# A change to a kernel

A Trainium2 kernel in raw Bass for eight cores. Each change is traced through the code before it is run; then its result is given, and at the end why.

## The inputs

From the reference program:

~~~python
kernel_name = 'mk_vit_tower_cls_d4_tok_img1024_r4_60f518'
~~~

The reference program's inputs, by name, type and shape, before any split over the cores:

~~~text
x: float32 [4, 5, 128, 128]
cls_tok: float32 [1, 1, 256]
L0_tok_W: float32 [320, 256]
L0_tok_gamma: float32 [256]
L0_attn_WQ: float32 [1024, 256]
L0_attn_bQ: float32 [1024]
L0_attn_WK: float32 [1024, 256]
L0_attn_bK: float32 [1024]
L0_attn_WV: float32 [1024, 256]
L0_attn_bV: float32 [1024]
L0_attn_WO: float32 [256, 1024]
L0_attn_bO: float32 [256]
L0_attn_Wg: float32 [1024, 256]
L0_attn_bg: float32 [1024]
L0_attn_alpha_logit: float32 [16, 64]
L0_attn_ln_gamma: float32 [256]
L0_attn_ln_beta: float32 [256]
L0_ffn_w1_shared: float32 [256, 1024]
L0_ffn_w2_shared: float32 [1024, 256]
L0_ffn_w1_routed: float32 [8, 256, 1024]
L0_ffn_w2_routed: float32 [8, 1024, 256]
L0_ffn_w_router: float32 [256, 8]
L1_attn_W_qkv: float32 [3072, 256]
L1_attn_b_qkv: float32 [3072]
L1_attn_W_o: float32 [256, 1024]
L1_attn_b_o: float32 [256]
L1_ffn_Wg: float32 [16, 256]
L1_ffn_W1: float32 [16, 256, 256]
L1_ffn_b1: float32 [16, 256]
L1_ffn_W2: float32 [16, 256, 256]
L1_ffn_b2: float32 [16, 256]
L1_ffn_W3: float32 [16, 256, 256]
L1_ffn_b3: float32 [16, 256]
L2_attn_Wq: float32 [256, 256]
L2_attn_Wk: float32 [256, 256]
L2_attn_Wv: float32 [256, 256]
L2_ffn_classifier_weight: float32 [40, 256]
L2_ffn_e_score_correction_bias: float32 [40]
L2_ffn_gate_up_proj: float32 [40, 256, 256]
L2_ffn_down_proj: float32 [32, 256, 128]
L3_attn_W_in: float32 [256, 1024]
L3_attn_W_delta: float32 [512, 512]
L3_attn_b_delta: float32 [512]
L3_attn_W_B: float32 [512, 16]
L3_attn_W_C: float32 [512, 16]
L3_attn_A_log: float32 [512, 16]
L3_attn_D_param: float32 [512]
L3_attn_W_out: float32 [512, 256]
L3_ffn_gate_w: float32 [8, 256]
L3_ffn_gate_b: float32 [8]
L3_ffn_w1: float32 [8, 1024, 256]
L3_ffn_b1: float32 [8, 1024]
L3_ffn_w2: float32 [8, 256, 1024]
L3_ffn_b2: float32 [8, 256]
~~~

## The kernel

This version passes the check below. Parts that the changes do not touch are left out, as marked.

~~~python
from contextlib import ExitStack
import numpy as np
import concourse.bass as bass
from concourse import mybir
P = 128
D = 256
C = D // P
CORES = 8
B = 4
N = 257
T = N + 1
OWN = 130
# ... lines 13 to 22 left out
H4 = 4
QUADS = 4
HP = 8
A0_W = 4 * C * P + D + 4 + P
A1_W = 3 * C * P + D + 3 + P
# ... lines 28 to 38 stand in the diff
        self.dn_parts = 1 if gated else self.groups
        self.bank_slots = 4 if width <= OWN else 2
        self.route_bank = 4 if gated else 6
# ... lines 42 to 51 stand in the diff
        table[n] = (at, at + w)
        at += w
    return table, at
CONSTS, CONST_W = columns(("ident", P), ("mean", P), ("headones", P), ("expo", NEXP), ("expo_r", NEXP), ("causal", SCW),
                          ("hide_key", 2 * P), ("hide_query", 2 * P), ("unpad", 2 * 64), ("block16", QUADS * 16), ("k_one", 1), ("first", C * OWN), ("carry", 1), ("late", 1))
# ... lines 57 to 59 left out
LOADS = [("a0", n, A0_W) for n in range(HP)] + FFNS[0].loads()
# ... lines 61 to 63 left out
PLACE = {(what, which): k for k, (what, which, _) in enumerate(LOADS)}
# ... lines 65 to 70 left out
def build(nc, dram, out):
    f32 = mybir.dt.float32
    fr = mybir.dt.float32r
# ... lines 74 to 76 left out
    AX = mybir.AxisListType
    ctx = ExitStack()
    with ctx:
        def sb(name, shape, dtype=f32):
            return ctx.enter_context(nc.sbuf_tensor(name, shape, dtype))
        sems = {}
        def sem(name):
            if name not in sems:
                assert len(sems) < 157, sorted(sems)
                sems[name] = ctx.enter_context(nc.semaphore(name))
            return sems[name]
        HT = sb("HT", [P, C, T])
        HO = sb("HO", [P, C, OWN])
        XN = sb("XN", [P, C, T])
        XN2 = sb("XN2", [P, C, T])
        XC = sb("XC", [P, C, T])
# ... lines 93 to 102 left out
        cwt = sb("cwt", [P, T])
        ring = sb("ring", [P, RING, RING_W])
        region = (nc.sbuf_base + 31) // 32 * 32
        class Arena:
            def __init__(self, at):
                self.at = at
            def take(self, name, *shape, dtype=f32, rows=P):
                t = nc.alloc_sbuf_tensor_at(name, [P] + list(shape), dtype, offset=region + 4 * self.at)
                self.at += (int(np.prod(shape)) + 7) // 8 * 8
                assert region + 4 * self.at <= nc.sbuf_usable_end, (name, self.at)
                return t[tuple([slice(0, rows)] + [slice(None)] * len(shape))]
        ps = ctx.enter_context(nc.psum_tensor("ps", [P, 8, BANK], f32))
        def const(name):
            a, b = CONSTS[name]
            return consts[:, a:b]
# ... lines 118 to 123 left out
        def over(row, n):
            return row.unsqueeze(1).broadcast_to([row.shape[0], n, row.shape[1]])
        def raw(what, which=0):
            k = PLACE[what, which]
            return ring[:, k % RING, 0:LOADS[k][2]]
        def loaded(eng, what, which=0):
# ... lines 130 to 133 left out
        def keep_clock(pe, n, x=ident, bank=7):
            for _ in range(n):
                pe.matmul(ps[:, bank, 0:P], x, x, start=True, stop=True)
        class Norm:
            count = high_count = 0
            def __init__(self, src, dst, ready, w=T, scale=1.0, eps=0, gamma=None, hi=None):
                self.src, self.dst, self.ready, self.parts = src, dst, ready, list(enumerate(parts(w)))
                self.scale, self.eps, self.gamma, self.hi = scale, eps, gamma, hi
                self.n, self.first_high = Norm.count + 1, Norm.high_count + 1
                Norm.count += len(self.parts)
                Norm.high_count += len(self.parts) * (hi is not None)
            def done(self, i=-1):
                return sem("ln_out"), self.n + i % len(self.parts)
# ... lines 147 to 196 left out
        def split3(pe, out, w, x, first, last):
            for n, (i, j) in enumerate(((0, 0), (0, 1), (1, 0))):
                mm = pe.matmul(out, w[i], x[j], start=(first and n == 0), stop=(last and n == 2))
            return mm
# ... lines 201 to 210 left out
        ar = Arena(floor)
# ... lines 212 to 247 left out
        ar = Arena(floor)
# ... lines 249 to 266 left out
        def a0_pe(pe):
# ... lines 268 to 270 left out
            def project(n):
# ... lines 272 to 300 left out
            def scores(n):
                pe.wait_ge(sem("a0_prep"), n + 1)
                pe.wait_ge(sem("a0_prepg"), n + 1)
                def block(r0, r1, c0, lhs, rhs):
                    for h in range(2):
                        rows = slice(64 * h, 64 * h + 64)
# ... lines 307 to 324 left out
            def mix(n):
                pe.wait_ge(sem("pair_vsb"), n + 1)
                if n == HP - 1:
                    keep_clock(pe, 10)
                pe.wait_ge(sem("pair_added"), n + 1)
                pe.matmul(ps[:, 3, 0:1], const("headones"), lastp[:, n % 2:n % 2 + 1], start=True, stop=True).then_inc(sem("a0_last"), 1)
                for h in range(2):
                    pe.wait_ge(sem("a0_at"), 2 * n + h + 1)
                    o, v = ps[64 * h:64 * h + 64, 6, :], vt0[n % 2][:, :, 64 * h:64 * h + 64]
                    pe.matmul(o[:, 0:N], v[:, 0, :], at0[h][:, 0:SC0], start=True, stop=False)
                    mm = pe.matmul(o[:, P:N], v[:, 1, :], at0[h][:, SC0:SCW], start=False, stop=True)
                mm.then_inc(sem("pair_o"), 1)
# ... lines 337 to 510 left out
        class Layer:
            steps = preset = 0
            all = []
            def __init__(self, f, src, ready):
# ... lines 515 to 526 left out
                self.cw_dram = nc.dram_tensor(f"{self.p}_rows", (f.rows, w), f32, kind="Internal").ap()
                self.slots = f.ahead + 1
                self.place(Arena(floor))
            def sem(self, n):
                return sem(f"ff_{n}")
# ... lines 532 to 542 left out
            def wait(self, eng, n, v):
                if v > 0:
                    eng.wait_ge(*self.at(n, v))
            def done(self):
                return self.at("added", self.total("added"))
# ... lines 548 to 552 left out
            def logits_pe(self, pe):
                f = self.f
                pe.wait_ge(sem("wr_in"), 16)
                pe.wait_ge(*self.norm.done())
                for j, t0 in enumerate(self.tiles):
                    for k in range(C):
                        mm = pe.matmul(ps[:, f.route_bank, j * 40:j * 40 + f.experts], XN[:, k, t0:t0 + P], self.wr[:, k, :], start=(k == 0), stop=(k == C - 1))
                mm.then_inc(self.sem("logits"), 1)
            def turn(self, pe):
                self.wait(pe, "cw", 1)
# ... lines 563 to 575 stand in the diff
                        self.wait(eng, f"rows{i}", 16)
                        return tile[:, u - a, :]
            def hidden(self, pe, u, g):
                f, w = self.f, self.f.width
                if f.split:
                    self.wait(pe, "wu", f.groups * u + g + 1)
# ... lines 582 to 613 left out
            def high_up(self, act, u, g):
                src, load = self.src("up", u)
                loaded(act, *load)
                if u >= self.slots:
                    self.wait(act, "hps", self.f.groups * (u - self.slots) + g + 1)
                act.copy(self.up_piece(self.wu[u % self.slots][0], g), self.up_piece(src, g)).then_inc(self.sem("wuhi"), 1)
            def low_up(self, dve, u, g):
                src, _ = self.src("up", u)
                hi, lo = (self.up_piece(x, g) for x in self.wu[u % self.slots])
                self.wait(dve, "wuhi", u * self.f.groups + g + 1)
                dve.tensor_tensor(lo, self.up_piece(src, g), hi.bitcast(f32), ALU.subtract).then_inc(self.sem("wu"), 1)
            def high_dn(self, act, u, g):
# ... lines 626 to 628 left out
                self.wait(act, "out", u + 1 - len(self.wd))
                act.copy(self.dn_piece(self.wd[s][0], g), self.dn_piece(src, g)).then_inc(self.sem("wdhi"), 1)
            def low_dn(self, dve, u, g):
                src, _ = self.src("dn", u)
                hi, lo = (self.dn_piece(x, g) for x in self.wd[u % len(self.wd)])
                self.wait(dve, "wdhi", u * self.f.dn_parts + g + 1)
                dve.tensor_tensor(lo, self.dn_piece(src, g), hi.bitcast(f32), ALU.subtract).then_inc(self.sem("wd"), 1)
# ... lines 636 to 663 left out
            def top(self, dve, k, e, v, r):
# ... lines 665 to 678 left out
            def route_act(self, act):
# ... lines 680 to 683 left out
                if self.p == "f1":
                    self.wait(act, "logits", 1)
                    act.activation(self.lg[:, :, 0:e], self.logits(), ACT.Exp, scale=-1.0).then_inc(self.sem("prob"), 1)
            def route_dve(self, dve):
# ... lines 688 to 690 left out
                scale = spread(red[:, 2, :], e)
                chosen, value = r[:, :, 0:e], v[:, :, 0:e]
                self.wait(dve, "logits", 1)
                if self.p in ("f0", "f2"):
                    yield from st(dve, dve.tensor_reduce(red[:, 0, :], logits, AX.X, ALU.max))
                    dve.tensor_tensor(self.lg[:, :, 0:e], logits, spread(red[:, 0, :], e), ALU.subtract).then_inc(self.sem("shifted"), 1)
# ... lines 697 to 699 left out
                if self.p == "f0":
# ... lines 701 to 705 left out
                    last = dve.tensor_tensor(x[:, :, 1:e + 1], x[:, :, 1:e + 1], scale, ALU.mult)
                if self.p == "f1":
# ... lines 708 to 718 left out
                    last = dve.scalar_tensor_tensor(x[:, :, 0:e], x[:, :, 0:e], 2.5, scale, ALU.mult, ALU.mult)
# ... lines 720 to 728 left out
                if self.p == "f3":
                    yield from st(dve, dve.tensor_tensor(value, logits, over(vec("gate_b"), nt), ALU.add))
                    yield from self.top(dve, 1, e, v, r)
                    last = dve.tensor_tensor(x[:, :, 0:e], chosen, value, ALU.not_equal)
                last.then_inc(self.sem("cw"), 1)
            def turned(self, dve):
                f = self.f
                self.wait(dve, "cwps", 1)
                dve.tensor_copy(self.cwt, ps[0:f.rows, f.route_bank + 1, 0:f.width]).then_inc(self.sem("cwt"), 1)
        class Gated(Layer):
            def place(self, ar):
# ... lines 740 to 774 stand in the diff
                            self.wait(pe, "sig", G - 2)
                            self.wait(pe, "raw", G - 2)
                            self.hidden(pe, s, g).then_inc(self.sem("hps"), 1)
                        if (s, g) == self.turn_at:
# ... lines 779 to 782 left out
            def output(self, pe, o):
                f, w = self.f, self.f.width
                self.wait(pe, "wd", o + 1)
                self.wait(pe, "hid", o + 1)
                if o == 0:
                    self.wait(pe, "cwt", 1)
                if self.p == "f1" and o == 0:
                    for d in range(C):
                        pe.matmul(ps[:, 4 + d, 0:w], vec("f1_b2")[0:16, d * P:(d + 1) * P], self.cwt, start=True, stop=False)
# ... lines 792 to 798 stand in the diff
                f, w = self.f, self.f.width
# ... lines 800 to 813 stand in the diff
                            self.wait(act, "raw", G - 1)
                            bias = vec("f1_b1")[:, s * f.mt + g:s * f.mt + g + 1] if self.p == "f1" else 0.0
# ... lines 816 to 846 stand in the diff
                            self.wait(dve, "hid", s - len(self.prod) + 1)
                            x, q = self.bank(G, 1), self.prod[s % len(self.prod)][:, g, :]
                            if self.p == "f1":
                                ins = dve.scalar_tensor_tensor(q, x, vec("f1_b3")[:, s * f.mt + g:s * f.mt + g + 1], self.sig[G % 2], ALU.add, ALU.mult)
# ... lines 851 to 883 stand in the diff
                al = Arena(weights_at)
                if f.split:
                    self.wu, self.wd = ([[al.take(f"{p}{n}{s}{x}", 2048, dtype=fr) for x in ("hi", "lo")] for s in range(2)] for n in ("wu", "wd"))
                    self.hid = [[ar.take(f"{p}hid{s}{x}", f.mt, w, dtype=fr) for x in ("hi", "lo")] for s in (1, 0)][::-1]
# ... lines 888 to 895 left out
            def bank(self, G, i):
# ... lines 897 to 907 left out
            def pe(self, pe):
                f, w = self.f, self.f.width
                self.norm.pe(pe)
                pe.wait_ge(*(self.norm.high() if f.split else self.norm.done()))
                def unit_hidden(u):
                    for g in range(f.groups):
                        G = u * f.groups + g
# ... lines 915 to 918 left out
                def outputs(u):
                    bank = self.out_bank(u)
                    if u == 1:
                        self.wait(pe, "cwt", 1)
                    self.wait(pe, "taken", u - 1)
                    if not f.split:
                        loaded(pe, "f3_dn", u)
                    for d in range(C):
                        if u == 0 and d == 1:
                            self.turn(pe)
                        for m in range(f.mt):
                            col, first, last = m * D + d * P, m == 0, m == f.mt - 1
                            out = ps[:, bank + d, 0:w]
                            if d == 0 and m % 2 == 0:
                                G = u * f.groups + m // 2 + 1
                                if f.split:
                                    self.wait(pe, "wd", G)
                                    self.wait(pe, "hid", G)
# ... lines 937 to 950 left out
            def act(self, act):
# ... lines 952 to 955 left out
                for u in range(f.units):
                    for g in range(f.groups):
                        G = u * f.groups + g
                        self.wait(act, "hps", G + 1)
                        if f.split:
                            self.wait(act, "hid", G - 2)
                            act.activation(self.raw[G % 3], self.bank_pair(G), ACT.Silu).then_inc(self.sem("sig"), 1)
                        else:
                            self.wait(act, "out", u - 1)
                            for i in range(2):
                                m = 2 * g + i
                                ins = act.activation(self.hid[u % 2][0][:, m, :], self.bank(G, i), ACT.Relu,
                                                     bias=vec("f3_b1")[:, u * f.mt + m:u * f.mt + m + 1])
                            ins.then_inc(self.sem("sig"), 1)
                        if f.split and u + 1 < f.units:
# ... lines 971 to 980 stand in the diff
            def dve(self, dve):
                f, w = self.f, self.f.width
                self.tokens_dve(dve)
                route = self.route_dve(dve)
# ... lines 985 to 987 left out
                def scale(u):
# ... lines 989 to 997 left out
                    ins.then_inc(self.sem("taken"), 1)
                    if u == f.units - 1:
                        self.wait(dve, "taken", u + 1)
                        self.wait(dve, "added", u)
                        dve.tensor_tensor(self.h[:, :, 0:w], self.h[:, :, 0:w], o, ALU.add).then_inc(self.sem("added"), 1)
                for u in range(f.units):
# ... lines 1004 to 1007 left out
                    for g in range(f.groups):
                        G = u * f.groups + g
                        hid = self.hid[u % 2]
                        if f.split:
# ... lines 1012 to 1014 left out
                            hi, lo = (x[:, 2 * g:2 * g + 2, :] for x in hid)
                            dve.tensor_copy(hi, r).then_inc(self.sem("hi"), 1)
# ... lines 1017 to 1023 left out
                        if f.split:
                            self.low_dn(dve, u, g)
                            self.wait(dve, "hi", G + 1)
                            dve.tensor_tensor(lo, r, hi.bitcast(f32), ALU.subtract).then_inc(self.sem("hid"), 1)
# ... lines 1028 to 1035 left out
            def pool(self, pool):
                w = self.f.width
                for u in range(self.f.units - 1):
                    self.wait(pool, "added", u)
                    self.wait(pool, "taken", u + 1)
                    pool.tensor_tensor(self.h[:, :, 0:w], self.h[:, :, 0:w], self.scaled[u % 2], ALU.add).then_inc(self.sem("added"), 1)
        f0 = Plain(FFNS[0], HT, h_a0)
        n1 = Norm(HT, XN2, f0.done(), scale=1.0 + RMS_EPS, eps=2, hi=xs[0])
        ar = Arena(attn)
# ... lines 1045 to 1054 left out
        def a1_pe(pe):
            n1.pe(pe)
            pe.wait_ge(*n1.high())
            def project(n):
# ... lines 1059 to 1085 left out
            def mix(n):
                pe.wait_ge(sem("pair_added"), HP + 1 + n + 1)
                if n == HP - 1:
                    keep_clock(pe, 7)
                pe.wait_ge(sem("a1_vs"), n + 1)
                for h in range(2):
                    o = ps[64 * h:64 * h + 64, 6, :]
                    pe.matmul(o[:, 0:N], vs1[:, 0, 64 * h:64 * h + 64], at1[h][:, 0:SC0], start=True, stop=False)
                    mm = pe.matmul(o[:, P:N], vs1[:, 1, 64 * h:64 * h + 64], at1[h][:, SC0:SCW], start=False, stop=True)
                mm.then_inc(sem("pair_o"), 1)
# ... lines 1096 to 1113 left out
        def a1_act(act):
# ... lines 1115 to 1119 left out
            def take(n):
                w = raw("a1", n)
                act.wait_ge(sem("a1_proj"), n + 1)
                act.activation(q1[n % 2], ps[:, 0, 0:N], ACT.Identity, bias=w[:, 1024:1025])
                act.activation(k1[n % 2], ps[:, 1, 0:N], ACT.Identity, bias=w[:, 1025:1026]).then_inc(sem("pair_qk"), 1)
            def exps(n):
                for h in range(2):
                    act.wait_ge(sem("a1_max"), 2 * n + h + 1)
                    for i, (a, b, c) in enumerate(((0, SC0, 0), (SC0, SCW, T))):
                        e = act.activation(at1[h][:, a:b], ps[:, 4 + h, c:c + b - a], ACT.Exp, bias=nmax1[:, h, i:i + 1], accum_out=sum1[:, h, i:i + 1])
                    e.then_inc(sem("a1_exp"), 1)
# ... lines 1131 to 1145 left out
        def a1_dve(dve):
# ... lines 1147 to 1169 left out
            def hide(n):
                dve.wait_ge(sem("pair_s"), 2 * HP + 2 * n + 2)
                for h in range(2):
                    dve.tensor_reduce(nmax1[:, h, 0:1], ps[:, 4 + h, 0:SC0], AX.X, ALU.max, negate=True)
                    dve.tensor_reduce(nmax1[:, h, 1:2], ps[:, 4 + h, T:T + SC1], AX.X, ALU.max, negate=True).then_inc(sem("a1_max"), 1)
            def values(n):
                dve.wait_ge(sem("pair_vsb"), HP + n + 1)
                dve.wait_ge(sem("a1_exp"), 2 * n + 2)
                dve.reciprocal(rs1, sum1).then_inc(sem("a1_rs"), 1)
# ... lines 1179 to 1183 left out
            def take(n):
                dve.wait_ge(sem("pair_o"), HP + n + 1)
                dve.tensor_copy(og1[:, 0:N - 1], ps[:, 6, 0:N - 1])
                dve.tensor_tensor(og1[:, N - 1:N], ps[:, 6, N - 1:N], vl1[:, n % 2:n % 2 + 1], ALU.add).then_inc(sem("pair_og"), 1)
# ... lines 1188 to 1210 left out
        f1 = Gated(FFNS[1], HT, h_a1)
        n2 = Norm(HT, XN, f1.done())
        ar = Arena(floor)
        HEADS = H4 * QUADS
        HALVES, UNITS2 = 2 * QUADS, 4 * QUADS
        q2, k2 = ([ar.take(f"{x}{j}", N) for j in range(QUADS)] for x in ("q2", "k2"))
        vt2, vr2 = ar.take("vt2", 2, HEADS, 32), ar.take("vr2", HEADS, 32, rows=HEADS)
        qlx2, kl2 = ar.take("qlx2", QUADS, H4, 32), ar.take("kl2", QUADS, HEADS)
        nmx2, ml2 = ar.take("nmx2", QUADS, 2, H4, 32), ar.take("ml2", QUADS)
# ... lines 1220 to 1232 stand in the diff
            wv = lambda k: raw("a2v")[:, k * D:(k + 1) * D]
            def values():
                loaded(pe, "a2v")
                for t in range(2):
                    for k in range(C):
# ... lines 1238 to 1241 left out
            def project(j):
                b = 4 + 2 * (j % 2)
                loaded(pe, "a2")
                if j >= 2:
                    pe.wait_ge(sem("a2_qk"), j - 1)
                for i in range(2):
                    for k in range(C):
# ... lines 1249 to 1274 stand in the diff
            def last_keys():
                pe.wait_ge(sem("a2_qm"), QUADS)
                for j in range(QUADS):
                    mm = pe.matmul(ps[0:HEADS, 7, 0:N], kl2[:, j], q2[j], start=(j == 0), stop=(j == QUADS - 1))
                mm.then_inc(sem("a2_lps"), 1)
            def unit(u):
# ... lines 1281 to 1342 stand in the diff
                b = 4 + 2 * (j % 2)
                act.wait_ge(sem("a2_proj"), 2 * j + 1)
                act.activation(q2[j], ps[:, b, 0:N], ACT.Copy, scale=QS)
                act.wait_ge(sem("a2_proj"), 2 * j + 2)
                act.activation(k2[j], ps[:, b + 1, 0:N], ACT.Identity, bias=const("k_one")).then_inc(sem("a2_qk"), 1)
            def exps(u):
# ... lines 1349 to 1359 stand in the diff
            for j in range(QUADS):
# ... lines 1361 to 1376 stand in the diff
                dve.wait_ge(sem("a2_vps"), 1)
                dve.wait_ge(sem("a2_zero"), 4)
                for t in range(2):
                    dve.tensor_copy(vt2[:, t, :, 0:ONE], ps[:, 0, t * D:(t + 1) * D].rearrange("p (h x) -> p h x", x=16))
                own_head = ident[0:HEADS, 0:HEADS]
                dve.tensor_copy(vr2[:, :, ONE], own_head)
                dve.tensor_tensor(vr2[:, :, 0:ONE], ps[0:HEADS, 1, 0:D].rearrange("p (h x) -> p h x", x=16), spread(own_head, 16), ALU.mult).then_inc(sem("a2_vsb"), 1)
            def last_token(j):
                dve.wait_ge(sem("a2_qk"), j + 1)
# ... lines 1386 to 1394 stand in the diff
                dve.scalar_tensor_tensor(q2[j][:, N - 1:N], const("k_one"), ml2[:, j:j + 1], q2[j][:, N - 1:N], ALU.mult, ALU.add)
# ... lines 1396 to 1427 stand in the diff
            pool.memset(vt2[:, :, :, ONE:32], 0.0).then_inc(sem("a2_zero"), 1)
            pool.wait_ge(sem("a2_zero"), 1)
            pool.memset(vt2[:, :, :, ONE], 1.0).then_inc(sem("a2_zero"), 1)
            pool.memset(vr2, 0.0).then_inc(sem("a2_zero"), 1)
            pool.memset(nmx2, 0.0).then_inc(sem("a2_zero"), 1)
        h_a2 = (sem("a2_taken"), 2)
        f2 = Gated(FFNS[2], HT, h_a2)
        XP = XN2
        n3 = Norm(HT, XP, f2.done())
        ar = Arena(a3_floor)
# ... lines 1438 to 1473 left out
        def a3_pe(pe):
# ... lines 1475 to 1533 left out
            def total(q):
# ... lines 1535 to 1538 left out
                rows = 1 if j % 2 else 2
# ... lines 1540 to 1628 left out
        def a3_dve(dve):
# ... lines 1630 to 1632 left out
            first = const("first").bitcast(u32).rearrange("p (c t) -> p c t", t=OWN)
# ... lines 1634 to 1651 left out
                dve.scalar_tensor_tensor(dg3[:, 0, n, :], over(ident, 2), const("late"), spread(bt_out[0][:, n], P), ALU.mult, ALU.mult).then_inc(sem("a3_dg_low"), 1)
# ... lines 1653 to 1678 left out
            dve.tensor_scalar(bt3[:, 0, :], bt_out[0], const("late"), None, ALU.mult).then_inc(sem("a3_bt"), 1)
# ... lines 1680 to 1703 left out
        def a3_pool(pool):
            def diagonals(j):
                n = slice(2 * j, 2 * j + 2)
                for t in range(2):
                    pool.tensor_tensor(dg3[:, t, n, :], over(ident, 2), spread(bt3[:, t, n], P), ALU.mult).then_inc(sem("a3_dg_high"), 1)
# ... lines 1709 to 1729 left out
        f3 = Plain(FFNS[3], HO, h_a3)
        def freed(k):
            what, u, _ = LOADS[k]
            return {"a0": (sem("pair_y"), u + 1), "a1": (sem("pair_y"), HP + u + 1), "a2": (sem("a2_proj"), 2 * QUADS), "a2v": (sem("a2_vps"), 1),
# ... lines 1734 to 1738 left out
        def source(k):
            what, u, _ = LOADS[k]
            return dram["w_" + what][u]
        block = ctx.enter_context(nc.Block())
# ... lines 1743 to 1749 stand in the diff
            sp.wait_ge(*f3.done())
            sp.dma_start(out.rearrange("(c p) t -> p c t", p=P), HO[:, :, :]).then_inc(sem("stored"), 16)
            sp.wait_ge(sem("stored"), 16)
        @block.tensor
        def _(pe):
# ... lines 1755 to 1765 left out
        def _(act):
# ... lines 1767 to 1777 left out
        def _(dve):
# ... lines 1779 to 1786 left out
            f2.dve(dve)
            a3_dve(dve)
            f3.dve(dve)
        @block.gpsimd
# ... lines 1791 to 1797 stand in the diff
            f3.pool(pool)
def constants(core):
    out = np.zeros((P, CONST_W), np.float32)
    r = np.arange(P)
# ... lines 1802 to 1834 left out
def layouts(i):
# ... lines 1836 to 1850 left out
    for m in range(HP):
        rows = slice(m * P, (m + 1) * P)
# ... lines 1853 to 1858 left out
    for m in range(HP):
        rows = slice(m * P, (m + 1) * P)
# ... lines 1861 to 1875 left out
    gu, dn = i["L2_ffn_gate_up_proj"], i["L2_ffn_down_proj"]
# ... lines 1877 to 1899 left out
~~~

## The check

Each version is built for the chip and then run in the instruction-level simulator with its race detector on. The run must end, and the outputs must be finite and agree with the reference within bounds. A version can fail by a data race, a semaphore race, a deadlock, NaN or inf, wrong values, a read of memory that it has not written, or a refusal by the build. The simulator fills memory that was never written with NaN and refuses most reads of bytes that still belong to an earlier tile.

## Change 1, to the kernel above

~~~diff
--- before.py
+++ after.py
@@ -28,11 +28,11 @@
 A2_W = QUADS * 2 * C * P
 DI, NS, KT = 512, 16, 4
 class Ffn:
-    def __init__(self, name, units, mt, gated, experts, rows, top, width, ahead, lag, up_load, dn_load):
+    def __init__(self, name, units, mt, gated, experts, rows, top, width, ahead, lag, lead, up_load, dn_load, loads_first):
         self.name, self.units, self.mt, self.gated = name, units, mt, gated
         self.experts, self.rows, self.top, self.width = experts, rows, top, width
-        self.ahead, self.lag = ahead, lag
-        self.up_load, self.dn_load = up_load, dn_load
+        self.ahead, self.lag, self.lead = ahead, lag, lead
+        self.up_load, self.dn_load, self.loads_first = up_load, dn_load, loads_first
         mats = 2 if gated else 1
         self.groups = mt * mats // 2
         self.up_w, self.dn_w = mats * C * mt * P, mt * D
@@ -42,10 +42,10 @@
         self.split = name != "f3"
     def loads(self):
         up = [(u - self.ahead, f"{self.name}_up", u // self.up_load, self.up_load * self.up_w) for u in range(0, self.units, self.up_load)]
-        dn = [(u + self.lag, f"{self.name}_dn", u // self.dn_load, self.dn_load * self.dn_w) for u in range(0, self.units, self.dn_load)]
+        dn = [(u + self.lag - self.lead, f"{self.name}_dn", u // self.dn_load, self.dn_load * self.dn_w) for u in range(0, self.units, self.dn_load)]
         return [x[1:] for x in sorted(up + dn, key=lambda x: x[0])]
-FFNS = [Ffn("f0", 9, 8, False, 8, 9, 2, T, 1, 0, 1, 1), Ffn("f1", 16, 2, True, 16, 16, 4, T, 3, 6, 2, 4),
-        Ffn("f2", 32, 1, True, 40, 33, 6, T, 5, 11, 4, 8), Ffn("f3", 8, 8, False, 8, 8, 1, OWN, 1, 0, 1, 1)]
+FFNS = [Ffn("f0", 9, 8, False, 8, 9, 2, T, 1, 0, 0, 1, 1, 9), Ffn("f1", 16, 2, True, 16, 16, 4, T, 3, 7, 2, 2, 4, 10),
+        Ffn("f2", 32, 1, True, 40, 33, 6, T, 5, 13, 7, 4, 8, 10), Ffn("f3", 8, 8, False, 8, 8, 1, OWN, 1, 0, 0, 1, 1, 8)]
 def columns(*parts):
     at, table = 0, {}
     for n, w in parts:
@@ -563,13 +563,12 @@
                 for j, t0 in enumerate(self.tiles):
                     mm = pe.transpose(ps[0:self.f.rows, self.f.route_bank + 1, t0:t0 + P], self.cw[:, j, 0:self.f.rows], ident)
                 mm.then_inc(self.sem("cwps"), 1)
-            def rows_out(self, act):
-                self.wait(act, "cwt", 1)
-                act.dma_start(self.cw_dram, self.cwt).then_inc(self.sem("rows_out"), 16)
-            def rows_in(self, act):
-                self.wait(act, "rows_out", 16)
+            def rows(self, sp):
+                self.wait(sp, "cwt", 1)
+                sp.dma_start(self.cw_dram, self.cwt).then_inc(self.sem("rows_out"), 16)
+                self.wait(sp, "rows_out", 16)
                 for i, (a, b, tile) in enumerate(self.chunks):
-                    act.dma_start(tile, self.cw_dram[a:b, :].unsqueeze(0).broadcast_to([P, b - a, self.f.width])).then_inc(self.sem(f"rows{i}"), 16)
+                    sp.dma_start(tile, self.cw_dram[a:b, :].unsqueeze(0).broadcast_to([P, b - a, self.f.width])).then_inc(self.sem(f"rows{i}"), 16)
             def weight_row(self, eng, u):
                 for i, (a, b, tile) in enumerate(self.chunks):
                     if a <= u < b:
@@ -740,35 +739,29 @@
                 f, p, w = self.f, self.p, self.f.width
                 al = Arena(weights_at)
                 self.wu = [[al.take(f"{p}wu{s}{x}", f.up_w, dtype=fr) for x in ("hi", "lo")] for s in range(self.slots)]
-                self.wd = [[al.take(f"{p}wd{s}{x}", f.dn_w, dtype=fr) for x in ("hi", "lo")] for s in range(4)]
+                self.wd = [[al.take(f"{p}wd{s}{x}", f.dn_w, dtype=fr) for x in ("hi", "lo")] for s in range({"f1": 5, "f2": 11}[p])]
                 cut = f.rows // 2
                 early = al.take(f"{p}rowsa", cut, w)
                 assert al.at <= floor
                 self.hid = [[ar.take(f"{p}hid{s}{x}", f.groups, w, dtype=fr) for x in ("hi", "lo")] for s in range(3)]
-                self.prod = [ar.take(f"{p}prod{s}", f.groups, w) for s in range(f.lag + 4)]
+                self.prod = [ar.take(f"{p}prod{s}", f.groups, w) for s in range(f.lag + 2)]
                 self.sig = [ar.take(f"{p}sig{s}", w) for s in range(2)]
                 late = ar.take(f"{p}rowsb", f.rows - cut, w)
-                first = 2
-                self.chunks = [(0, first, early[:, 0:first, :]), (first, cut, early[:, first:cut, :]), (cut, f.rows, late)]
+                first, second = 1, 4
+                self.chunks = [(0, first, early[:, 0:first, :]), (first, second, early[:, first:second, :]), (second, cut, early[:, second:cut, :]), (cut, f.rows, late)]
             def bank(self, G, i):
                 return ps[:, (0, 2, 6)[G % 3] + i, 0:self.f.width]
             def steps_range(self):
-                return range(self.f.units + self.f.lag + 3)
+                return range(self.f.units + self.f.lag + 2)
             @property
             def turn_at(self):
-                return {"f1": (4, 0), "f2": (6, 0)}[self.p]
-            @property
-            def out_at(self):
-                return {"f1": (4, 1), "f2": (6, 0)}[self.p]
-            @property
-            def in_at(self):
-                return {"f1": (6, 1), "f2": (9, 0)}[self.p]
+                return {"f1": (3, 0), "f2": (4, 0)}[self.p]
             def pe(self, pe):
                 f, w = self.f, self.f.width
                 self.norm.pe(pe)
                 pe.wait_ge(*self.norm.high())
                 for s in self.steps_range():
-                    o = s - f.lag - 3
+                    o = s - f.lag - 2
                     for g in range(f.groups):
                         G = s * f.groups + g
                         if s < f.units:
@@ -792,7 +785,7 @@
                 fresh, final = o == 0 and self.p != "f1", o == f.units - 1
                 for d in range(C):
                     for m in range(f.mt):
-                        mm = split3(pe, ps[:, 4 + d, 0:w], [x[:, m * D + d * P:m * D + (d + 1) * P] for x in self.wd[o % 4]],
+                        mm = split3(pe, ps[:, 4 + d, 0:w], [x[:, m * D + d * P:m * D + (d + 1) * P] for x in self.wd[o % len(self.wd)]],
                                     [x[:, m, :] for x in self.hid[o % 3]], fresh and m == 0, final and m == f.mt - 1)
                 mm.then_inc(self.sem("out"), 1)
             def act(self, act):
@@ -800,14 +793,10 @@
                 self.norm.act(act)
                 self.route_act(act)
                 for s in self.steps_range():
-                    v, l = s - f.lag, s - f.lag - 1
+                    v, r = s - f.lag + f.lead, s - f.lag
                     if s == f.units:
                         ready_table(act, ACT.Ln)
                     for g in range(f.groups):
-                        if g == 0 and 0 <= l < f.units:
-                            self.wait(act, "raws", l + 1)
-                            self.wait(act, "out", l - 2)
-                            act.copy(self.hid[l % 3][0], self.prod[l % len(self.prod)]).then_inc(self.sem("hi"), 1)
                         if s < f.units:
                             G = s * f.groups + g
                             self.wait(act, "hps", G + 1)
@@ -816,31 +805,36 @@
                             act.activation(self.sig[G % 2], self.bank(G, 0), ACT.Silu, bias=bias).then_inc(self.sem("sig"), 1)
                         if s + f.ahead < f.units:
                             self.high_up(act, s + f.ahead, g)
-                        if (s, g) == self.out_at:
-                            self.rows_out(act)
-                        if (s, g) == self.in_at:
-                            self.rows_in(act)
                         if g:
                             continue
+                        if 0 <= r < f.units:
+                            self.wait(act, "raws", r + 1)
+                            self.wait(act, "out", r - 2)
+                            act.copy(self.hid[r % 3][0], self.prod[r % len(self.prod)]).then_inc(self.sem("hi"), 1)
                         if 0 <= v < f.units:
                             self.high_dn(act, v, 0)
             def dve(self, dve):
                 f, w = self.f, self.f.width
                 self.tokens_dve(dve)
                 route = self.route_dve(dve)
-                if self.p == "f2":
-                    next(route)
+                for _ in range({"f1": 7, "f2": 9}[self.p]):
                     next(route)
                 for s in self.steps_range():
-                    v, l = s - f.lag, s - f.lag - 2
+                    v, r, l = s - f.lag + f.lead, s - f.lag, s - f.lag - 1
+                    if 0 <= r < f.units:
+                        row = self.weight_row(dve, r)
+                        self.wait(dve, "raw", f.groups * (r + 1))
+                        q = self.prod[r % len(self.prod)]
+                        dve.tensor_tensor(q, q, over(row, f.groups), ALU.mult).then_inc(self.sem("raws"), 1)
+                    if 0 <= l < f.units:
+                        self.wait(dve, "hi", l + 1)
+                        hi, lo = self.hid[l % 3]
+                        dve.tensor_tensor(lo, self.prod[l % len(self.prod)], hi.bitcast(f32), ALU.subtract).then_inc(self.sem("hid"), 1)
                     for g in range(f.groups):
                         if (s, g) == self.turn_at:
                             for _ in route:
                                 pass
-                        if g == 0 and 0 <= l < f.units:
-                            self.wait(dve, "hi", l + 1)
-                            hi, lo = self.hid[l % 3]
-                            dve.tensor_tensor(lo, self.prod[l % len(self.prod)], hi.bitcast(f32), ALU.subtract).then_inc(self.sem("hid"), 1)
+                            self.turned(dve)
                         if s < f.units:
                             G = s * f.groups + g
                             self.wait(dve, "sig", G + 1)
@@ -851,33 +845,22 @@
                             else:
                                 ins = dve.tensor_tensor(q, x, self.sig[G % 2], ALU.mult)
                             ins.then_inc(self.sem("raw"), 1)
-                        if s == 0 and g == 0 and self.p == "f1":
-                            next(route)
-                        if v < 0:
-                            next(route, None)
+                        next(route, None)
                         if s + f.ahead < f.units:
                             self.low_up(dve, s + f.ahead, g)
-                        if (s, g) == self.turn_at:
-                            self.turned(dve)
-                        if v < 0:
-                            next(route, None)
-                        if g == 0 and 0 <= v < f.units:
-                            self.low_dn(dve, v, 0)
+                        next(route, None)
+                    if 0 <= v < f.units:
+                        self.low_dn(dve, v, 0)
                 if self.p == "f2":
                     self.wait(dve, "zero", 2)
                 self.wait(dve, "out", f.units)
                 dve.tensor_tensor(HT[:, :, :], HT[:, :, :], ps[:, 4:6, 0:w], ALU.add).then_inc(self.sem("added"), 1)
             def pool(self, pool):
-                f = self.f
-                for v in range(f.units):
-                    cwb = self.weight_row(pool, v)
-                    self.wait(pool, "raw", f.groups * (v + 1))
-                    q = self.prod[v % len(self.prod)]
-                    pool.tensor_tensor(q, q, over(cwb, f.groups), ALU.mult).then_inc(self.sem("raws"), 1)
-                    if self.p == "f2" and v == 24:
-                        pool.tensor_tensor(XC[:, :, :], XN[:, :, :], over(self.weight_row(pool, f.units), C), ALU.mult).then_inc(self.sem("zero"), 1)
-                        self.wait(pool, "zero", 1)
-                        pool.tensor_tensor(HT[:, :, :], HT[:, :, :], XC[:, :, :], ALU.add).then_inc(self.sem("zero"), 1)
+                if self.p == "f2":
+                    pool.wait_ge(*self.norm.done())
+                    pool.tensor_tensor(XC[:, :, :], XN[:, :, :], over(self.weight_row(pool, self.f.units), C), ALU.mult).then_inc(self.sem("zero"), 1)
+                    self.wait(pool, "zero", 1)
+                    pool.tensor_tensor(HT[:, :, :], HT[:, :, :], XC[:, :, :], ALU.add).then_inc(self.sem("zero"), 1)
         class Plain(Layer):
             def place(self, ar):
                 f, p, w = self.f, self.p, self.f.width
@@ -971,10 +954,6 @@
                             self.high_up(act, u + 1, g)
                         if f.split:
                             self.high_dn(act, u, g)
-                        if (u, g) == (1, f.groups - 1):
-                            self.rows_out(act)
-                        if (u, g) == (2, 0):
-                            self.rows_in(act)
                 if f.split:
                     ready_table(act, ACT.Ln)
                     self.wait(act, "out", f.units - 1)
@@ -1220,13 +1199,15 @@
         pt2 = [ar.take(f"pt2{i}", 2, H4, N) for i in range(2)]
         pl2 = ar.take("pl2", N, rows=HEADS)
         os2 = [ar.take(f"os2{i}", N) for i in range(2)]
-        rc2, zo2 = ar.take("rc2", N), ar.take("zo2", N)
+        rc2, zo2 = ([ar.take(f"{x}{c}", N) for c in range(C)] for x in ("rc2", "zo2"))
         QS = 1.0 / 16
         ONE = 16
+        LAST = HALVES
+        PHASE1 = [(0, 0), (1, 0), (2, 0), (3, 4), (4, 0), (LAST, 4), (5, 0), (6, 4), (7, 0)]
+        SLOT2 = [2 * (u % 3) for u in range(UNITS2 - 2)] + [0, 2]
+        FINAL2 = [4, 0]
         def unit2(u):
             return u // 4, u // 2 % 2, u % 2
-        def unit_bank(u):
-            return 2 * (u % 3)
         def a2_pe(pe):
             n2.pe(pe)
             pe.wait_ge(*n2.done())
@@ -1249,26 +1230,35 @@
                         col = ((2 * j + i) * C + k) * P
                         mm = pe.matmul(ps[:, b + i, 0:N], raw("a2")[:, col:col + P], XN[:, k, 0:N], start=(k == 0), stop=(k == C - 1))
                     mm.then_inc(sem("a2_proj"), 1)
-            def score(n):
+            def free(bank):
+                if bank:
+                    pe.wait_ge(sem("a2_qk"), QUADS)
+                    for n in taken[bank][-1:]:
+                        pe.wait_ge(*((sem("a2_ml"), 1) if n == LAST else (sem("a2_m"), n + 1)))
+                else:
+                    pe.wait_ge(sem("a2_vsb"), 1)
+                    for n in taken[bank][-1:]:
+                        pe.wait_ge(sem("a2_m"), n + 1)
+            taken = {0: [], 4: []}
+            def score(n, bank):
+                free(bank)
+                taken[bank].append(n)
+                if n == LAST:
+                    pe.wait_ge(sem("a2_ql"), QUADS)
+                    for j in range(QUADS):
+                        mm = pe.matmul(ps[:, bank + j, 0:N], qlx2[:, j].rearrange("p h x -> p (h x)"), k2[j], start=True, stop=True)
+                    mm.then_inc(sem("a2_sl"), 1)
+                    return
                 j, i = n // 2, n % 2
                 pe.wait_ge(sem("a2_qk"), j + 1)
-                if n:
-                    pe.wait_ge(sem("a2_m"), n)
-                else:
-                    pe.wait_ge(sem("a2_vsb"), 1)
+                if n >= 2:
+                    keep_clock(pe, 2, bank=bank)
                 for h in range(H4):
                     r = slice(32 * h, 32 * h + 32)
-                    mm = pe.matmul(ps[:, h, 0:N], q2[j][r, i * P:(i + 1) * P], k2[j][r, :], start=True, stop=True)
+                    mm = pe.matmul(ps[:, bank + h, 0:N], q2[j][r, i * P:(i + 1) * P], k2[j][r, :], start=True, stop=True)
                 mm.then_inc(sem("a2_s"), 1)
-            def last_queries():
-                pe.wait_ge(sem("a2_qk"), QUADS)
-                pe.wait_ge(sem("a2_ql"), QUADS)
-                for j in range(QUADS):
-                    mm = pe.matmul(ps[:, 4 + j, 0:N], qlx2[:, j].rearrange("p h x -> p (h x)"), k2[j], start=True, stop=True)
-                mm.then_inc(sem("a2_sl"), 1)
             def place(j):
-                pe.wait_ge(sem("a2_ml"), 1)
-                pe.wait_ge(sem("a2_m"), 2 * j + 2)
+                pe.wait_ge(sem("a2_m"), max(7, 2 * j + 2))
                 for i in range(2):
                     mm = pe.transpose(ps[:, 4 + j, i * P:(i + 1) * P], nmx2[:, j, i].rearrange("p h x -> p (h x)"), ident)
                 mm.then_inc(sem("a2_t"), 1)
@@ -1281,62 +1271,58 @@
                 j, t, p = unit2(u)
                 if u < 2:
                     pe.wait_ge(sem("a2_m"), HALVES)
-                if u == 2:
-                    pe.wait_ge(sem("a2_qm"), 2)
-                pe.wait_ge(sem("a2_qm"), j + 1)
-                if u >= 3:
-                    pe.wait_ge(sem("a2_e"), u - 2)
+                pe.wait_ge(sem("a2_qm"), max(j + 1, 2 if u >= 2 else 1))
+                if u in SAME_SLOT:
+                    pe.wait_ge(sem("a2_e"), SAME_SLOT[u] + 1)
                 for i in range(2):
                     h = 2 * p + i
                     r = slice(32 * h, 32 * h + 32)
-                    mm = pe.matmul(ps[:, unit_bank(u) + i, 0:N], k2[j][r, t * P:(t + 1) * P], q2[j][r, :], start=True, stop=True)
+                    mm = pe.matmul(ps[:, SLOT2[u] + i, 0:N], k2[j][r, t * P:(t + 1) * P], q2[j][r, :], start=True, stop=True)
                 mm.then_inc(sem("a2_u"), 1)
-            def mix(j):
+            SAME_SLOT = {u: max(x for x in range(u) if SLOT2[x] == SLOT2[u]) for u in range(3, UNITS2)}
+            def mix(m):
+                j, t = m // 2, m % 2
                 b = 6 + j % 2
-                pe.wait_ge(sem("a2_e"), 4 * j + 4)
-                if j == 0:
-                    pe.wait_ge(sem("a2_qm"), QUADS)
-                    pe.wait_ge(sem("a2_el"), 1)
-                if j >= 2:
-                    pe.wait_ge(sem("a2_taken"), 1)
-                for t in range(2):
-                    for h in range(H4):
-                        pe.matmul(ps[32 * h:32 * h + 32, b, 0:N], vt2[:, t, H4 * j + h, :], pt2[j % 2][:, t, h, :],
-                                  start=(t == 0), stop=(t == 1), skip_group_check=True)
-                pe.matmul(ps[:, b, 0:N], vr2[:, H4 * j:H4 * (j + 1), :].rearrange("p h x -> p (h x)"), pl2, start=False, stop=True, skip_group_check=True).then_inc(sem("a2_o"), 1)
+                if t == 0:
+                    if j == 0:
+                        pe.wait_ge(sem("a2_el"), 1)
+                    if j >= 2:
+                        pe.wait_ge(sem("a2_os"), j - 1)
+                    pe.matmul(ps[:, b, 0:N], vr2[:, H4 * j:H4 * (j + 1), :].rearrange("p h x -> p (h x)"), pl2, start=True, stop=False, skip_group_check=True)
+                pe.wait_ge(sem("a2_e"), 2 * m + 2)
+                for h in range(H4):
+                    mm = pe.matmul(ps[32 * h:32 * h + 32, b, 0:N], vt2[:, t, H4 * j + h, :], pt2[j % 2][:, t, h, :],
+                                   start=False, stop=(t == 1), skip_group_check=True)
+                mm.then_inc(sem("a2_o"), 1)
             def final(c):
                 pe.wait_ge(sem("a2_os"), 2 * c + 2)
+                pe.wait_ge(sem("a2_e"), (12, UNITS2)[c])
                 for b in range(2):
                     for i in range(2):
-                        mm = pe.matmul(ps[64 * i:64 * i + 64, 6 + b, 0:N], const("unpad")[:, 64 * b:64 * b + 64], os2[i], start=True, stop=True)
+                        mm = pe.matmul(ps[64 * i:64 * i + 64, FINAL2[c] + b, 0:N], const("unpad")[:, 64 * b:64 * b + 64], os2[i], start=True, stop=True)
                 mm.then_inc(sem("a2_f"), 1)
             values()
             project(0)
             project(1)
-            score(0)
-            project(2)
-            score(1)
-            project(3)
-            score(2)
-            last_queries()
-            for n in range(3, HALVES):
-                score(n)
-                if n >= 4:
-                    place(n - 4)
-            for u in range(4):
+            for n, (which, bank) in enumerate(PHASE1):
+                score(which, bank)
+                if n < 2:
+                    project(n + 2)
+            for j in range(QUADS):
+                place(j)
+            for u in range(3):
                 unit(u)
             last_keys()
-            for j in range(QUADS):
-                for x in range(4):
-                    if j + 1 < QUADS:
-                        unit(4 * (j + 1) + x)
-                    if x == 1:
-                        mix(j)
-                    if x == 3 and j % 2:
-                        if j == QUADS - 1:
-                            keep_clock(pe, 4, bank=0)
-                        final(j // 2)
-            keep_clock(pe, 6, bank=0)
+            for m in range(2 * QUADS):
+                for u in (2 * m + 3, 2 * m + 4):
+                    if u == UNITS2 - 2:
+                        final(0)
+                    if u < UNITS2:
+                        unit(u)
+                mix(m)
+            keep_clock(pe, 4, bank=2)
+            final(1)
+            keep_clock(pe, 10, bank=2)
         def a2_act(act):
             n2.act(act)
             def projected(j):
@@ -1349,11 +1335,11 @@
                 j, t, p = unit2(u)
                 act.wait_ge(sem("a2_u"), u + 1)
                 if j >= 2:
-                    act.wait_ge(sem("a2_o"), j - 1)
-                b = unit_bank(u)
+                    act.wait_ge(sem("a2_o"), 2 * (j - 1))
+                b = SLOT2[u]
                 act.activation(pt2[j % 2][:, t, 2 * p:2 * p + 2, :], ps[:, b:b + 2, 0:N], ACT.Exp).then_inc(sem("a2_e"), 1)
             def take(j):
-                act.wait_ge(sem("a2_o"), j + 1)
+                act.wait_ge(sem("a2_o"), 2 * (j + 1))
                 if j >= 2:
                     act.wait_ge(sem("a2_f"), 1)
                 act.copy(os2[j % 2], ps[:, 6 + j % 2, 0:N]).then_inc(sem("a2_os"), 1)
@@ -1361,16 +1347,22 @@
                 projected(j)
             for k in range(f2.f.ahead):
                 f2.high_up(act, k, 0)
-            for u in range(4):
+            for u in range(3):
                 exps(u)
             act.wait_ge(sem("a2_lps"), 1)
             act.activation(pl2, ps[0:HEADS, 7, 0:N], ACT.Exp).then_inc(sem("a2_el"), 1)
-            for j in range(QUADS):
-                for x in range(4):
-                    if j + 1 < QUADS:
-                        exps(4 * (j + 1) + x)
-                    if x == 2:
-                        take(j)
+            for m in range(2 * QUADS):
+                for u in (2 * m + 3, 2 * m + 4):
+                    if u < UNITS2:
+                        exps(u)
+                if m >= 2 and m % 2 == 0:
+                    take(m // 2 - 1)
+            take(QUADS - 1)
+            b = FINAL2[1]
+            act.wait_ge(sem("a2_f"), 2)
+            act.activation(rc2[1], ps[:, b + 1, 0:N], ACT.Ln).then_inc(sem("a2_ln"), 1)
+            act.wait_ge(sem("a2_ln"), 1)
+            act.activation(rc2[1], rc2[1], ACT.Exp, scale=-1.0).then_inc(sem("a2_inv"), 1)
         def a2_dve(dve):
             n2.dve(dve)
             def taken_values():
@@ -1386,9 +1378,13 @@
                 heads = const("block16")[:, j * HEADS:(j + 1) * HEADS]
                 dve.tensor_scalar(qlx2[:, j], spread(heads[:, H4 * j:H4 * (j + 1)], 32), q2[j][:, N - 1:N], None, ALU.mult)
                 dve.tensor_scalar(kl2[:, j], heads, k2[j][:, N - 1:N], None, ALU.mult).then_inc(sem("a2_ql"), 1)
-            def maxima(n):
+            def maxima(n, bank):
+                if n == LAST:
+                    dve.wait_ge(sem("a2_sl"), 1)
+                    dve.tensor_reduce(ml2, ps[:, bank:bank + QUADS, 0:N], AX.X, ALU.max, negate=True).then_inc(sem("a2_ml"), 1)
+                    return
                 dve.wait_ge(sem("a2_s"), n + 1)
-                dve.tensor_reduce(nmx2[:, n // 2, n % 2, :, ONE], ps[:, 0:H4, 0:N], AX.X, ALU.max, negate=True).then_inc(sem("a2_m"), 1)
+                dve.tensor_reduce(nmx2[:, n // 2, n % 2, :, ONE], ps[:, bank:bank + H4, 0:N], AX.X, ALU.max, negate=True).then_inc(sem("a2_m"), 1)
             def lowered(j):
                 dve.wait_ge(sem("a2_ql"), j + 1)
                 dve.wait_ge(sem("a2_ml"), 1)
@@ -1396,32 +1392,25 @@
                 dve.wait_ge(sem("a2_t"), j + 1)
                 dve.tensor_tensor(q2[j][:, 0:N - 1], q2[j][:, 0:N - 1], ps[:, 4 + j, 0:N - 1], ALU.add).then_inc(sem("a2_qm"), 1)
             def add(c):
+                b = FINAL2[c]
                 dve.wait_ge(sem("a2_f"), c + 1)
-                dve.reciprocal(rc2, ps[:, 7, 0:N]).then_inc(sem("a2_rc"), 1)
-                dve.wait_ge(sem("a2_rc"), c + 1)
-                dve.tensor_tensor(zo2, ps[:, 6, 0:N], rc2, ALU.mult).then_inc(sem("a2_zo"), 1)
+                if c == 0:
+                    dve.reciprocal(rc2[0], ps[:, b + 1, 0:N]).then_inc(sem("a2_rc"), 1)
+                dve.wait_ge(sem(("a2_rc", "a2_inv")[c]), 1)
+                dve.tensor_tensor(zo2[c], ps[:, b, 0:N], rc2[c], ALU.mult).then_inc(sem("a2_zo"), 1)
                 dve.wait_ge(sem("a2_zo"), c + 1)
-                dve.tensor_tensor(HT[:, c, 0:N], HT[:, c, 0:N], zo2, ALU.add).then_inc(sem("a2_taken"), 1)
+                dve.tensor_tensor(HT[:, c, 0:N], HT[:, c, 0:N], zo2[c], ALU.add).then_inc(sem("a2_taken"), 1)
             taken_values()
             last_token(0)
-            maxima(0)
-            last_token(1)
-            maxima(1)
-            last_token(2)
-            last_token(3)
-            maxima(2)
-            dve.wait_ge(sem("a2_sl"), 1)
-            dve.tensor_reduce(ml2, ps[:, 4:4 + QUADS, 0:N], AX.X, ALU.max, negate=True).then_inc(sem("a2_ml"), 1)
-            for n in range(3, HALVES):
-                maxima(n)
-                if n >= 5:
-                    lowered(n - 5)
-            lowered(QUADS - 1)
-            for k in range(f2.f.ahead - 2):
+            for n, (which, bank) in enumerate(PHASE1):
+                maxima(which, bank)
+                if n < 3:
+                    last_token(n + 1)
+            for j in range(QUADS):
+                lowered(j)
+            for k in range(f2.f.ahead):
                 f2.low_up(dve, k, 0)
             add(0)
-            for k in range(f2.f.ahead - 2, f2.f.ahead):
-                f2.low_up(dve, k, 0)
             add(1)
         def a2_pool(pool):
             pool.wait_ge(*f1.done())
@@ -1743,7 +1732,10 @@
         @block.sync
         def _(sp):
             tok_load(sp)
+            rows_at = {PLACE[f"{x.p}_up", 0] + x.f.loads_first: x for x in (f0, f1, f2, f3)}
             for k, (_, _, words) in enumerate(LOADS):
+                if k in rows_at:
+                    rows_at[k].rows(sp)
                 if k >= RING:
                     sp.wait_ge(*freed(k - RING))
                 sp.dma_start(ring[:, k % RING, 0:words], source(k)).then_inc(sem(f"ring{k % RING}"), 16)
@@ -1791,7 +1783,6 @@
         def _(pool):
             a0_pool(pool)
             f0.pool(pool)
-            f1.pool(pool)
             a2_pool(pool)
             f2.pool(pool)
             a3_pool(pool)
~~~

### Trace

1. Hunks in order.
- `Ffn`: adds `lead`, `loads_first`. f1 lag 7 lead 2, f2 lag 13 lead 7. `dn` load keys become `u + lag - lead`.
- `rows_out`/`rows_in` on Activation become `rows(sp)`.
- `Gated.place`: `wd` has 5 or 11 slots, `prod` lag+2, four row chunks. Turn moves to s=3 or s=4.
- Gated PE: `o = s-lag-2`. Act copies unit r. DVE multiplies by the row and subtracts l. Pool only does the f2 zero row. `f1.pool` is dropped.
- Plain act: row DMAs removed.
- a2: split `rc2`/`zo2`, `PHASE1` over banks 0 and 4, `SLOT2`, `FINAL2`, half mixes, Ln/Exp reciprocal on act.
- sp loop: `rows_at`.

2. Weight space. f1: wu 4·2·1024=8192, wd 5·2·512=5120, rowsa 8·258=2064, total 15376 words. f2: wu 6·2·512=6144, wd 11·2·256=5632, rowsa 4128, total 15904. Plain f0 takes 4·2048 for wu and 4·2048 for wd = 16384 from the same `weights_at`. The value of `floor` is in left-out lines, but both gated totals stay under f0's need. Prod: f1 10 to 9 slots, f2 stays at 15.

3. prod reuse. At step s DVE writes `prod[s % 9]`, the slot of unit s-9. Its last reader, the subtraction of l=s-9, ran at step s-1. `self.wait(dve, "hid", s - len(self.prod) + 1)` asks for hid ≥ s-8, just that one. f2: slot of s-15, last read at s-1, hid ≥ s-14. Closed. The in-place multiply waits raw ≥ groups·(r+1), so same-engine RAW is covered.

4. hid. Act writes `hid[r%3][0]` after out ≥ r-2, so unit r-3 is consumed. DVE writes lo of the same slot after hi ≥ l+1, which follows act's wait. PE at step s outputs o=s-lag-2, whose lo was made at DVE step s-1. Could a cycle form? DVE step s needs act's copy of r-1, from act step s-1, needing raws from DVE step s-1 and out from PE step s-2. It only points backwards. The last step, units+lag+1, gives o=units-1.

5. wd. f1: v=s-5, wait out ≥ v+1-5=s-9, reached by o=s-10 at PE step s-1. f2: v=s-6, out ≥ s-16, older still. Both writer and reader use `len(self.wd)` as modulus.

6. Turn. f1, s=3, g=0: DVE drains route, then `turned` waits cwps. PE must first issue hidden G=6, wanting sig ≥4 and raw ≥4, and DVE has raw 6. PE then turns. f2, s=4: G=4, raw ≥2, held at 4. Bank 5 is read before output o=0, which waits cwt.

7. Route steps before the loop. The first `next` waits logits. The old f1 act already waits logits in `route_act` before its first sig, so PE issues logits without needing sig. f2 already stepped twice there. No cycle appears.

8. sp order. The row DMAs now sit in the load stream, so can a load before them need something that only happens after rows arrive? f2 keys: up -5,-1,3,7,11,15,19,23; dn 6,14,22,30. Order: up0 up1 up2 dn0 up3 up4 dn1 up5 up6 dn2 | up7 dn3, with rows before index 10. Index 9 needs freed(9-RING). dn0 (index 3) holds units 0..7, and its last low_dn is v=7 at the end of step 13, while row 0 is needed at the start of step 13. So RING ≤6 would deadlock, and RING ≥7 lets index 9 wait at most on index 2, up2 (units 8..11, copied by s=6). RING is in a left-out line, so the printed lines cannot decide it.

9. f1 order: up0..up4 dn0 up5 up6 dn1 up7 | dn2 dn3. With RING 7, index 9 waits on up2, units 4 and 5, copied at s=1,2. Row 0 is wanted at s=7. f0: rows before index 9, and index 8 waits at most on early units. f3: index 7 likewise. These close for RING 7 or more.

10. Fourth chunk. `rows3` is a new name. The base arithmetic in `at` is left out, so it is undecided here. Chunk counts already came from `enumerate(self.chunks)`.

11. f2 pool. `pool.wait_ge(*self.norm.done())` orders XN and the HT reads of the norm, and `weight_row(pool, 32)` waits the last chunk. The final HT add waits zero 2. f1 now has no Pool work, and a2_pool waits `f1.done()`.

12. a2 phase 1. PE: 0(b0), project 2, 1(b0), project 3, 2(b0), 3(b4), 4(b0), LAST(b4), 5(b0), 6(b4), 7(b0). Waits: 1→m1, 2→m2, 3→qk4, 4→m3, LAST→m4 and ql4, 5→m5, 6→ml, 7→m6. DVE order matches, and ql reaches 4 after maxima(2). `keep_clock(pe, 2, bank=bank)` comes after `free`, so no reader is in the bank.

13. place writes bank 4+j after m ≥7, meaning maxima(6) read 4..7. nmx2 of j=3 needs m 8, covered by the max. lowered writes q2 0:256 after a2_t, behind all scores on PE. The last column is not read by scores.

14. Units. Slots are 0,2,4 repeating up to u=13 at slot 2, then 14→0 (after 12), 15→2 (after 13). u=2 writes banks 4,5 after qm ≥2. last_keys waits qm 4 before bank 7, which also frees bank 6. mix(0) waits el, freeing bank 7 for j=1.

15. mix. The vr2 matmul has start=True over all 128 partitions, then eight per-quadrant start=False. By the Trainium skill's PSUM page, the first clears bits over bank × quadrants and sets them, so the rest add. e ≥2m+2 matches units 2m, 2m+1. j≥2 waits os ≥j-1. exps for j≥2 wait o ≥2(j-1), both halves of j-2.

16. Finals. final(0) comes at m=5 before unit 14: os 2 comes from take(1) in act m=4, needing o ≥4, and e ≥12 frees banks 4,5. take(2) wants f ≥1, issued at m=5. final(1) in banks 0,1 waits e 16. Bank 2 for the clock matmuls is free since mix(7) waited e 16.

17. add(1): act reads bank 1, DVE bank 0, different banks. The denominator is a positive sum of exps, so Ln is finite. zo2[1] waits a2_inv, written by act before the read.

18. Weighing: every printed slot and bank count closes. The riskiest new access is the row read by DVE fed from the sp stream, where a short ring would hang. The position 10 for f2 is exactly the last one that RING=7 permits, which suits a deliberately fitted value. The line that closes it is `rows_at[k].rows(sp)` ahead of index 10. A pass is expected, with deadlock as the remaining risk.

Verdict before the run: it passes the check (chance of passing: 77 in 100).

### Result

The version passed the check.

## Why change 1 passed

A near version failed with a semaphore race:

~~~text
SemaphoreRace: Activation (I-6124) increments semaphore 226:a2_rc from 1 to 2 and is not ordered after DVE (I-8117)'s wait for it >= 1, which can be met by DVE (I-8116) (incremented it to 1) and also by this update: on hardware the wait may pass after either.
~~~

From that version to this one:

~~~diff
--- before.py
+++ after.py
@@ -1200,5 +1200,5 @@
         pl2 = ar.take("pl2", N, rows=HEADS)
         os2 = [ar.take(f"os2{i}", N) for i in range(2)]
-        rc2, zo2 = [ar.take(f"rc2{c}", N) for c in range(C)], ar.take("zo2", N)
+        rc2, zo2 = ([ar.take(f"{x}{c}", N) for c in range(C)] for x in ("rc2", "zo2"))
         QS = 1.0 / 16
         ONE = 16
@@ -1363,5 +1363,5 @@
             act.activation(rc2[1], ps[:, b + 1, 0:N], ACT.Ln).then_inc(sem("a2_ln"), 1)
             act.wait_ge(sem("a2_ln"), 1)
-            act.activation(rc2[1], rc2[1], ACT.Exp, scale=-1.0).then_inc(sem("a2_rc"), 1)
+            act.activation(rc2[1], rc2[1], ACT.Exp, scale=-1.0).then_inc(sem("a2_inv"), 1)
         def a2_dve(dve):
             n2.dve(dve)
@@ -1397,8 +1397,8 @@
                 if c == 0:
                     dve.reciprocal(rc2[0], ps[:, b + 1, 0:N]).then_inc(sem("a2_rc"), 1)
-                dve.wait_ge(sem("a2_rc"), c + 1)
-                dve.tensor_tensor(zo2, ps[:, b, 0:N], rc2[c], ALU.mult).then_inc(sem("a2_zo"), 1)
+                dve.wait_ge(sem(("a2_rc", "a2_inv")[c]), 1)
+                dve.tensor_tensor(zo2[c], ps[:, b, 0:N], rc2[c], ALU.mult).then_inc(sem("a2_zo"), 1)
                 dve.wait_ge(sem("a2_zo"), c + 1)
-                dve.tensor_tensor(HT[:, c, 0:N], HT[:, c, 0:N], zo2, ALU.add).then_inc(sem("a2_taken"), 1)
+                dve.tensor_tensor(HT[:, c, 0:N], HT[:, c, 0:N], zo2[c], ALU.add).then_inc(sem("a2_taken"), 1)
             taken_values()
             last_token(0)
~~~

The easiest place to break is the second output half of the third attention block. Its reciprocal moved to Activation as Ln then Exp, while the first half keeps `dve.reciprocal(rc2[0], ...)`. Activation gets there through `act.wait_ge(sem("a2_f"), 2)`, and `final(1)` depends on the `a2_os` and `a2_e` counts. None of these depends on `add(0)` having passed its wait, or on its reciprocal having incremented `a2_rc`.

In the near version both producers incremented `a2_rc`. The message says Activation's step from 1 to 2 is not ordered after DVE's wait for >= 1, which I-8116 can meet and which that update can meet too. I-8116 is the reciprocal of `add(0)`, the only DVE instruction of the near version that increments `a2_rc`, and the wait for >= 1 is the one in front of the multiply of `add(0)`. Had Activation counted first, the multiply could have read `rc2[0]` before the reciprocal landed. That bad order is not run.

The passing version gives each producer its own count: Exp increments `a2_inv`, and `dve.wait_ge(sem(("a2_rc", "a2_inv")[c]), 1)` picks one by half. Each semaphore then has one increment and one waited value. The original kernel was protected because DVE made both `a2_rc` increments in order. The rule comes from the message. The split of `zo2` also differs, but the message does not speak of it. The simulator pass does not settle the chip.

The trace in hindsight. The forecast was right. Step 17 came closest to the fault of the near run: it ties the second half to `a2_inv` and separates banks 0 and 1, but it never asks whether a count shared with `a2_rc` would be ambiguous, the fault the near run shows. Steps 8 and 9 recount correctly: f2's index 9 would wait on index 3 at a ring of 6 and on index 2 at 7. They rest on `RING`, which is left out, as step 10 rests on the semaphore code in `at` and step 2 on `floor`. Step 18's "deliberately fitted value" is a guess. The pass settles in the simulator that the ring does not hang and the fourth chunk is waited for properly, and in the build that the space suffices.

To carry over. When one of two producers of a counted semaphore moves to another engine, check whether its increment is ordered, for every wait for the lower count, after that wait or after the increments that the wait counted. If it is ordered after neither, see that each producer has a semaphore of its own.
